# A change to a kernel

A Trainium2 kernel in raw Bass. Each change is traced through the code before it is run; then its result is given, and at the end why.

## The inputs

From the reference program:

~~~python
kernel_name = 'mk_conv_preact_d2_conv_nchw1024_r2_dc38d5'
_drawn_inputs = setup_inputs
def setup_inputs(seed: int=0):
    np.random.seed(seed)
    _w = jnp.asarray
    def _rec_inputs():
        import jax
        import jax.numpy as jnp
        _gk = jax.random.key(seed)
        x = -0.000125 + 0.9999 * jax.random.normal(jax.random.fold_in(_gk, 1), (8, 512, 32, 32), jnp.float32)
        return x
    x = _rec_inputs()
    def _L0_conv_setup():
        import jax, jax.numpy as jnp
        import numpy as np
        CS = 5
        PAD = CS // 2
        EPS = 1e-12
        key = jax.random.key(seed)
        k1, k2, k3 = jax.random.split(key, 3)
        B, C, H, W = (8, 512, 32, 32)
        OC, INC = (512, C + CS * CS)
        feature = jax.random.normal(k1, (B, C, H, W), dtype=jnp.float32)
        conv_w = jax.random.normal(k2, (OC, INC), dtype=jnp.float32) * 0.02
        conv_b = jax.random.normal(k3, (OC,), dtype=jnp.float32) * 0.02
        return {'feature': feature, 'conv_w': conv_w, 'conv_b': conv_b}
    _L0_conv_all = _L0_conv_setup()
    _L0_conv_in = {k: v for k, v in _L0_conv_all.items() if k in ('conv_w', 'conv_b')}
    del _L0_conv_all
    def _L1_conv_setup():
        import jax, jax.numpy as jnp
        import numpy as np
        K = 5
        PAD = K // 2
        EPS = 1e-12
        key = jax.random.key(seed)
        k1, k2, k3 = jax.random.split(key, 3)
        b, c, h, w = (8, 512, 32, 32)
        out_ch = 512
        feature = jax.random.normal(k1, (b, c, h, w), dtype=jnp.float32)
        conv_w = jax.random.normal(k2, (out_ch, c + K * K), dtype=jnp.float32) * 0.02
        conv_b = jax.random.normal(k3, (out_ch,), dtype=jnp.float32) * 0.02
        return {'feature': feature, 'conv_w': conv_w, 'conv_b': conv_b}
    _L1_conv_all = _L1_conv_setup()
    _L1_conv_in = {k: v for k, v in _L1_conv_all.items() if k in ('conv_w', 'conv_b')}
    del _L1_conv_all
    return {'x': x, 'L0_conv_conv_w': _L0_conv_in['conv_w'], 'L0_conv_conv_b': _L0_conv_in['conv_b'], 'L1_conv_conv_w': _L1_conv_in['conv_w'], 'L1_conv_conv_b': _L1_conv_in['conv_b']}
def setup_inputs(seed=0):
    import zlib
    import numpy as np
    out = dict(_drawn_inputs(seed))
    spreads = {}
    factors = {'L0_conv_conv_b': 4.569, 'L1_conv_conv_b': 4.788}
    for name, (base, spread) in spreads.items():
        noise = np.random.default_rng([zlib.crc32(name.encode()), seed]).standard_normal(out[name].shape)
        drawn = base * np.exp(spread * noise) if base else spread * noise
        out[name] = jnp.asarray(drawn.astype(out[name].dtype))
    for name, factor in factors.items():
        out[name] = (out[name] * factor).astype(out[name].dtype)
    return out
~~~

## The kernel

This version passes the check below. Parts that the changes do not touch are left out, as marked.

~~~python
from contextlib import ExitStack
import concourse.bass as bass
from concourse import mybir
ALU = mybir.AluOpType
ACT = mybir.ActivationFunctionType
AX = mybir.AxisListType
F32 = mybir.dt.float32
F16 = mybir.dt.float16
I32 = mybir.dt.int32
P = 128
HALF = 512
BATCHES, LAYERS = 8, 2
UNITS = BATCHES * LAYERS
TEAM = 4
RING = 4
XRING = 5
V_SCALE = 256.0
W_SCALE = 1024.0
def unit_layer(u):
    return u // TEAM % LAYERS
def unit_batch(u):
    return u // (LAYERS * TEAM) * TEAM + u % TEAM
ORDER = [(unit_layer(u), unit_batch(u)) for u in range(UNITS)]
assert sorted(ORDER) == [(l, b) for l in range(LAYERS) for b in range(BATCHES)]
def build(nc, x, w0, b0, w1, b1, out):
    B, C, HI, WI = x.shape
    PIX = HI * WI
    KT = C // P
    CI = w0.shape[1]
    S = 5
    R = S // 2
    NS = S * S
    GROUP = C // 32
    TR, TC = 8, 16
    DOWN, ACROSS = HI // TR, WI // TC
    BLOCKS = DOWN * ACROSS
    BR, BC = TR + 2 * R, TC + 2 * R
    BAND = BR * BC
    PAIRS = DOWN
# ... lines 40 to 44 left out
    RN_ROW = NS
    BACK = NS + 1
    NROWS = BACK + NS
    HALVES = 2
    FOLD = BLOCKS // HALVES
    H_PART = 64
# ... lines 51 to 59 left out
    ROWS_SZ = (NS + 1) * PSZ + S * A_PITCH
    WL_PITCH = BLOCKS * BAND + 4
    HL_PITCH = TC * (WL_PITCH + 1) - BC
# ... lines 63 to 68 stand in the diff
    biases = (b0, b1)
    x_v = x.rearrange("b (t p) h w -> b p t (h w)", p=P)
    out_v = out.rearrange("b (t p) h w -> b p t (h w)", p=P)
    ctx = ExitStack()
    with ctx:
        def sb(name, shape, dt):
            return ctx.enter_context(nc.sbuf_tensor(name, shape, dt))
        def ps(name, shape, dt):
            return ctx.enter_context(nc.psum_tensor(name, shape, dt))
        def sem(name):
            return ctx.enter_context(nc.semaphore(name))
        band_dram = nc.dram_tensor("band_dram", (2, GSZ), F32)
        rows_dram = nc.dram_tensor("rows_dram", (2, ROWS_SZ), F32)
        xs = sb("xs", [P, XRING, KT, PIX], F32)
        opnd = sb("opnd", [P, RING, 2, KT, PIX], F16)
        wh = sb("wh", [P, LAYERS, KT, C], F16)
        strips = sb("strips", [P, KT, ACROSS, HI * TC], F16)
        whh = sb("whh", [P, LAYERS, KT, C], F16)
        wl = sb("wl", [P, LAYERS, KT, C], F16)
        wvol = sb("wvol", [P, LAYERS, C], F16)
        vol = sb("vol", [P, 2, PIX], F16)
        v2 = sb("v2", [P, 2, PIX], F32)
# ... lines 91 to 100 left out
        act_out = sb("act_out", [P, 2, HALF], F32)
        ident = sb("ident", [P, P], F32)
        avg = sb("avg", [P, P], F32)
        stats = sb("stats", [P, KT, 2, BN], F32)
        mv = sb("mv", [P, KT, 2], F32)
        gmv = sb("gmv", [P, KT, 2], F32)
# ... lines 107 to 117 left out
        wmax = sb("wmax", [P, LAYERS, KT], F32)
        wup = sb("wup", [P, LAYERS, KT], F32)
        wdown = sb("wdown", [P, LAYERS, KT], F32)
        bias = sb("bias", [P, LAYERS, KT], F32)
# ... lines 122 to 136 stand in the diff
        w_low = sem("w_low")
        bn_step = sem("bn_step")
        group_avg = sem("group_avg")
        gn_step = sem("gn_step")
        gn_root = sem("gn_root")
        high = sem("high")
        twice = sem("twice")
        low = sem("low")
        stripped = sem("stripped")
        gram = sem("gram")
        band_sb = sem("band_sb")
# ... lines 148 to 152 left out
        rows_a = sem("rows_a")
# ... lines 154 to 156 left out
        corr_step = sem("corr_step")
        vol_in = sem("vol_in")
        conv = sem("conv")
        relu = sem("relu")
        x_sum = sem("x_sum")
        CONSTS = 10
        BN_STEPS = KT + KT + 2
        GN_STEPS = 11
        RN_STEPS = 8
# ... lines 166 to 172 stand in the diff
            if value > 0:
                eng.wait_ge(s, value)
        def ring_slot(b):
            return b % XRING
        def valid(u):
            return 0 <= u < UNITS
        def image(a):
            return a.rearrange("p (h w) -> p h w", w=WI)
        def framed(a):
            return a.rearrange("p (h w) -> p h w", w=PW)
        def held_rows(p):
            return max(p * TR - R, 0), min((p + 1) * TR + R, HI)
        def gram_at(u, p):
# ... lines 186 to 205 stand in the diff
            arrived = mirror_in if k >= EARLY else first_mirror_in
            base = k % 2 * ROWS_SZ
            run = QRUN - 2 * R
            rn_row = base + RN_ROW * PSZ
# ... lines 210 to 235 left out
        @block.sync
        def _(sp):
            def load(b):
# ... lines 239 to 247 stand in the diff
                    for t in tiles:
                        sp.wait_ge(x_sum, GROUPS * u + 2 * t + 2)
                        sp.dma_start(out_v[b, :, t, :], xs[:, ring_slot(b), t, :]).then_inc(x_out[t], 16)
            def tiles_in(u):
                b = unit_batch(u) + XRING if valid(u) and unit_layer(u) == 1 else BATCHES
                if b < BATCHES:
                    for t in range(KT):
                        sp.wait_ge(x_out[t], 16 * (b - XRING + 1))
                        sp.dma_start(xs[:, ring_slot(b), t, :], x_v[b, :, t, :]).then_inc(x_in[ring_slot(b)][t], 16)
            def band_through_dram(k):
# ... lines 258 to 265 left out
                for h in range(HALVES):
                    src = bass.AP(band_dram, q * GSZ + h * FOLD * BAND,
                                  [[WL_PITCH + 1, P], [BAND, FOLD], [1, REACH]])
                    sp.dma_start(skew[:, h:BLOCKS:HALVES, :], src).then_inc(skew_in, 16)
            def rows_to_dram(k):
                sp.wait_ge(rows_a, k + 1)
                wait(sp, corr_step, CORR_STEPS * (k - 1))
                base = k % 2 * ROWS_SZ
                for h in range(HALVES):
                    top = base + h * HALF_PSZ
                    at, n = h * H_PART, slice(h * (FRAME - HALF_PSZ), h * (FRAME - HALF_PSZ) + HALF_PSZ)
                    sp.dma_start(bass.AP(rows_dram, top, [[PSZ, NS + 1], [1, HALF_PSZ]]),
# ... lines 278 to 308 stand in the diff
        def _(pool):
            pool.memset(avg[:, :], 1.0 / GROUP).then_inc(const_step, 1)
            pool.memset(ident[:, :], 0.0).then_inc(const_step, 1)
            pool.wait_ge(const_step, 2)
            avg_v = avg[:, :].rearrange("p (g c) -> p g c", c=GROUP)
# ... lines 314 to 323 left out
            pool.memset(band[:, :, :], 0.0).then_inc(const_step, 1)
            pool.memset(vol[:, :, :], 0.0).then_inc(const_step, 1)
            pool.memset(wvol[:, :, :], 0.0).then_inc(const_step, 1)
# ... lines 327 to 334 stand in the diff
                    pool.wait_ge(w_high, W_HIGHS * l + t + 1)
                    pool.tensor_scalar(whh[:, l, t, :], wh[:, l, t, :], 0.5, 1.0, ALU.mult, ALU.mult
                                       ).then_inc(w_half, 1)
# ... lines 338 to 369 stand in the diff
                c0 = 0 if c == 0 else WI - HELD
                at = c * HALF // 2
                return pe.matmul(gram_at(u, p)[:, at:at + HELD * (r1 - r0)],
                                 strips[:, t, c, p * P:(p + 1) * P],
                                 image(opnd[:, u % RING, part, t, :])[:, r0:r1, c0:c0 + HELD],
                                 start=(t == 0 and part == 0 and (u > 0 or c == 0)),
                                 stop=(t == KT - 1 and part == 1 and (u > 0 or c == 1)))
            def first_products():
                for t in range(KT):
                    pe.wait_ge(high, t + 1)
                    pe.wait_ge(stripped, t + 1)
                    pe.wait_ge(low, t + 1)
                    for p in range(PAIRS):
                        for c in range(ACROSS):
                            for part in range(2):
                                last = product(0, p, c, t, part)
                        if t == KT - 1:
                            last.then_inc(gram, 1)
            def products(u, p):
                if p == 0:
                    pe.wait_ge(high, KT * (u + 1))
# ... lines 391 to 406 stand in the diff
                for m in range(KT):
                    cols = slice(n * P, (n + 1) * P) if n < KT else slice(C, CI)
                    last = pe.transpose(bank[0:cols.stop - cols.start, m * P:(m + 1) * P],
                                        w_raw[l][:, m, cols], ident[:, :])
# ... lines 411 to 479 stand in the diff
                    job = group_of(k, j)
                    if job is None:
# ... lines 482 to 494 stand in the diff
            act.activation(carrier[:, 0:1], ident[:, 0:1], ACT.Sqrt)
            def high_weights(l, n):
# ... lines 497 to 502 stand in the diff
                                   ).then_inc(w_high, 1)
            def deviations(u):
                act.wait_ge(gn_step, GN_STEPS * u + 4)
                act.activation(gstd[:, :], gvar[:, :], ACT.Sqrt).then_inc(gn_root, 1)
            def norm_tile(u, t):
                if t == 0:
                    act.wait_ge(gn_step, GN_STEPS * (u + 1))
# ... lines 510 to 517 stand in the diff
                if p == 0:
                    wait(act, band_out, 16 * PAIRS * u)
                r0, r1 = held_rows(p)
                bp, gp = band[:, p, :], gram_at(u, p)
                dst = bass.AP(bp.tensor, bp.offset + (r0 - (p * TR - R)) * BC + R,
                              [list(bp.ap[0]), [BAND - R, ACROSS], [BC, r1 - r0], [1, HELD]])
                src = bass.AP(gp.tensor, gp.offset,
                              [list(gp.ap[0]), [HALF // 2, ACROSS], [HELD, r1 - r0], [1, HELD]])
                act.activation(dst, src, ACT.Copy).then_inc(band_sb, 1)
            def lengths(u):
                act.wait_ge(rn_step, RN_STEPS * u + 1)
                act.activation(nrm[:, :], nsq[:, :], ACT.Sqrt).then_inc(rn_root, 1)
            def rows_out_of_psum(u):
# ... lines 531 to 594 stand in the diff
                    if valid(k + 1):
                        deviations(k + 1)
                    band_out_of_psum(k, 1)
                    if valid(k + 1):
                        norm_tile(k + 1, 0)
                    band_out_of_psum(k, 2)
                    band_out_of_psum(k, 3)
                    if valid(k + 1):
                        double_tile(k + 1, 0)
# ... lines 604 to 610 stand in the diff
                        double_tile(k + 1, j + 1)
                    if j == NORM_AT and valid(k):
                        lengths(k)
                    if j == TURN_AT and valid(k):
# ... lines 615 to 621 stand in the diff
                b = unit_batch(u)
                if unit_layer(u) == 0:
                    dve.wait_ge(x_in[ring_slot(b)][t], 16 * (b // XRING + 1))
                else:
                    dve.wait_ge(x_sum, GROUPS * (u - TEAM) + 2 * t + 2)
                for h in range(2):
                    last = dve.bn_stats(stats[:, t, h, :], xs[:, ring_slot(b), t, h * HALF:(h + 1) * HALF])
                last.then_inc(bn_step, 1)
            def stats_done(u):
                base = BN_STEPS * u
                wait(dve, group_avg, u)
                dve.wait_ge(bn_step, base + KT)
                for t in range(KT):
                    dve.bn_aggr(mv[:, t, :], stats[:, t, :, :].rearrange("p h s -> p (h s)")).then_inc(bn_step, 1)
                dve.wait_ge(bn_step, base + 2 * KT)
                dve.tensor_tensor(gtmp[:, :], mv[:, :, 0], mv[:, :, 0], ALU.mult).then_inc(bn_step, 1)
                dve.wait_ge(bn_step, base + 2 * KT + 1)
                dve.tensor_tensor(mv[:, :, 1], mv[:, :, 1], gtmp[:, :], ALU.add).then_inc(bn_step, 1)
# ... lines 640 to 646 stand in the diff
                dve.wait_ge(gn_step, base + 2)
                dve.tensor_tensor(gvar[:, :], gmv[:, :, 1], gtmp[:, :], ALU.subtract).then_inc(gn_step, 1)
                dve.wait_ge(gn_step, base + 3)
                dve.tensor_scalar(gvar[:, :], gvar[:, :], 0.0, 1e-5, ALU.max, ALU.add).then_inc(gn_step, 1)
                dve.wait_ge(gn_root, u + 1)
                dve.reciprocal(grs[:, :], gstd[:, :]).then_inc(gn_step, 1)
                dve.wait_ge(gn_step, base + 5)
                dve.tensor_tensor(gtmp[:, :], grs[:, :], grs[:, :], ALU.mult).then_inc(gn_step, 1)
                dve.wait_ge(gn_step, base + 6)
# ... lines 656 to 659 left out
                wait(dve, high, KT * u)
                dve.scalar_tensor_tensor(out=affine[:, 0, 0, :], in0=grs[:, :], scalar=V_SCALE, in1=gtmp[:, :],
                                         op0=ALU.mult, op1=ALU.mult).then_inc(gn_step, 1)
                dve.wait_ge(gn_step, base + 9)
                dve.scalar_tensor_tensor(out=affine[:, 0, 1, :], in0=gmv[:, :, 0], scalar=-1.0,
                                         in1=affine[:, 0, 0, :], op0=ALU.mult, op1=ALU.mult).then_inc(gn_step, 1)
                dve.wait_ge(gn_step, base + 10)
                dve.tensor_scalar(affine[:, 1, :, :], affine[:, 0, :, :], 2.0, None, ALU.mult).then_inc(gn_step, 1)
            def low_tile(u, t):
# ... lines 669 to 675 stand in the diff
                dve.tensor_copy(strips[:, t, :, :].rearrange("p c (h w) -> p c h w", w=TC),
                                opnd[:, u % RING, 0, t, :].rearrange("p (h c w) -> p c h w", c=ACROSS, w=TC)
                                ).then_inc(stripped, 1)
            def correlation(k):
                base = CORR_STEPS * k
                o, m, far, near = (framed(a[:, :])[:, :, 0:WI] for a in (own, mirror, rn_far, rn_own))
                total = image(corr[:, :])
                wait_views(dve, k)
                dve.tensor_tensor(m, m, near, ALU.mult).then_inc(corr_step, 1)
                dve.tensor_tensor(o, o, far, ALU.mult).then_inc(corr_step, 1)
                dve.wait_ge(corr_step, base + 2)
                dve.tensor_tensor(total, o, m, ALU.add).then_inc(corr_step, 1)
                dve.wait_ge(corr_step, base + 3)
                wait(dve, vol_in, 16 * VOL_PARTS * k)
                dve.tensor_scalar(corr_h[:, 0, :], corr[:, :], V_SCALE / 2, None, ALU.mult).then_inc(corr_step, 1)
                dve.wait_ge(corr_step, base + 4)
                dve.scalar_tensor_tensor(out=corr_h[:, 1, :], in0=corr[:, :], scalar=V_SCALE / 2,
                                         in1=corr_h[:, 0, :], op0=ALU.mult, op1=ALU.subtract).then_inc(corr_step, 1)
            def neighbours(k):
                base = RN_STEPS * k
                dve.wait_ge(skew_in, 32 * (k + 1))
                dve.tensor_scalar(nsq[:, :], skew[:, :, CENTRE], (V_SCALE * 1e-12) ** 2, None, ALU.max
                                  ).then_inc(rn_step, 1)
                dve.wait_ge(rn_root, k + 1)
                dve.reciprocal(rn0[:, :], nrm[:, :]).then_inc(rn_step, 1)
                dve.wait_ge(rn_step, base + 2)
                dve.tensor_tensor(rtmp[:, :], rn0[:, :], rn0[:, :], ALU.mult).then_inc(rn_step, 1)
                dve.wait_ge(rn_step, base + 3)
                dve.tensor_tensor(rtmp[:, :], rtmp[:, :], nsq[:, :], ALU.mult).then_inc(rn_step, 1)
                dve.wait_ge(rn_step, base + 4)
                dve.tensor_scalar(rtmp[:, :], rtmp[:, :], -0.5, 1.5, ALU.mult, ALU.add).then_inc(rn_step, 1)
                dve.wait_ge(rn_step, base + 5)
                wait(dve, turned, k)
                dve.tensor_tensor(nbr[:, :, RN_ROW], rn0[:, :], rtmp[:, :], ALU.mult).then_inc(rn_step, 1)
                dve.wait_ge(rn_step, base + 6)
                sk, n = skew[:, :, :], nbr[:, :, :]
                scale = bass.AP(n.tensor, n.offset + RN_ROW, [list(n.ap[0]), [H_PART, BLOCKS], [0, S], [0, S]])
                for at, first, step_ in ((0, 0, 1), (BACK, REACH - 1, -1)):
                    src = bass.AP(sk.tensor, sk.offset + first,
                                  [list(sk.ap[0]), [REACH, BLOCKS], [step_, S], [step_ * BC, S]])
                    dst = bass.AP(n.tensor, n.offset + at, [list(n.ap[0]), [H_PART, BLOCKS], [S, S], [1, S]])
# ... lines 717 to 735 stand in the diff
                    dve.tensor_tensor(wl[:, l, n, :], w_turned_at(l, n), wh[:, l, n, :], ALU.subtract
                                      ).then_inc(w_low, 1)
                    return
                dve.wait_ge(w_high, W_HIGHS * (l + 1))
                dve.tensor_tensor(wvol[64:64 + NS, l, :], w_turned_at(l, n)[0:NS, :], wvol[0:NS, l, :],
                                  ALU.subtract).then_inc(w_low, 1)
            def added(u, g):
                m, n = g // 2, g % 2
# ... lines 744 to 765 stand in the diff
            for t in range(KT):
# ... lines 767 to 808 stand in the diff
                if valid(k + 1):
                    for t in range(2):
                        low_tile(k + 1, t)
                        strip_tile(k + 1, t)
# ... lines 813 to 819 stand in the diff
                    if j in (1, 2) and valid(k + 1):
                        low_tile(k + 1, j + 1)
                    if valid(k + 1):
                        for t in {1: (2,), 3: (3,)}.get(j, ()):
                            strip_tile(k + 1, t)
# ... lines 825 to 837 stand in the diff
    import concourse.bacc as _bacc
    from concourse import mybir as _mybir
# ... lines 840 to 851 left out
~~~

## The check

Each version is built for the chip and then run in the instruction-level simulator with its race detector on. The run must end, and the outputs must be finite and agree with the reference within bounds. A version can fail by a data race, a semaphore race, a deadlock, NaN or inf, wrong values, a read of memory that it has not written, or a refusal by the build. The simulator fills memory that was never written with NaN and refuses most reads of bytes that still belong to an earlier tile.

## Change 1, to the kernel above

~~~diff
--- before.py
+++ after.py
@@ -63,6 +63,7 @@
     GSZ = TR * HL_PITCH + TC
     HELD = TC + R
     GROUPS = 2 * KT
+    BANKS = 5
     BN = 6
     assert (B, UNITS) == (BATCHES, B * LAYERS) and BAND * 2 <= HALF and ACROSS == 2 and TR * TC == P
     weights = (w0, w1)
@@ -122,15 +123,17 @@
         w_raw = [a[:, 0:KT * CI].rearrange("p (t n) -> p t n", t=KT) for a in (
             opnd[:, RING - 1, :, :, :].rearrange("p a t n -> p (a t n)").bitcast(F32),
             xs[:, XRING - 1, :, :].rearrange("p t n -> p (t n)"))]
-        conv_ps = ps("conv_ps", [P, 4, HALF], F32)
+        conv_ps = ps("conv_ps", [P, BANKS, HALF], F32)
         gram_ps = ps("gram_ps", [P, 2, HALF], F32)
-        turn_ps = ps("turn_ps", [P, 2, HALF], F32)
+        turn_ps = ps("turn_ps", [P, HALF], F32)
         const_step = sem("const_step")
-        w_in = [sem(f"w_in{l}") for l in range(LAYERS)]
+        w_in = [[sem(f"w_in{l}_{m}") for m in range(KT)] for l in range(LAYERS)]
+        bias_in = [sem(f"bias_in{l}") for l in range(LAYERS)]
         x_in = [[sem(f"x_in{q}_{t}") for t in range(KT)] for q in range(XRING)]
         x_out = [sem(f"x_out{t}") for t in range(KT)]
         w_step = sem("w_step")
         w_scaled = sem("w_scaled")
+        w_scaled_act = sem("w_scaled_act")
         w_turned = sem("w_turned")
         w_high = sem("w_high")
         w_half = sem("w_half")
@@ -166,7 +169,7 @@
         CORR_STEPS = 5
         VOL_PARTS = 3
         VIEWS = 3 + QUARTERS
-        W_STEPS = 5
+        W_STEPS = KT + 5
         W_HIGHS = KT + 2
         W_LOWS = KT + 1
         def wait(eng, s, value):
@@ -186,20 +189,28 @@
             return conv_ps[:, p, :] if u == 0 else gram_ps[:, p % 2, :]
         def w_turned_at(l, n):
             if l == 0:
-                return gram_ps[:, n, :] if n < 2 else conv_ps[:, n - 2, :]
+                return gram_ps[:, n, :] if n < 2 else conv_ps[:, 6 - n, :]
             return gram_ps[:, n % 2, :]
+        def conv_at(u, g):
+            return conv_ps[:, (GROUPS * u + g + PAIRS) % BANKS, :]
+        def v2_at(u, t):
+            return xs[:, TEAM - 1, t - 2, :] if u < 2 and t >= 2 else v2[:, t % 2, :]
+        def v2_free(u, t):
+            if u < 2:
+                return KT * (u - 1) + t + 1
+            return KT + t + 1 if u == 2 and t < 2 else KT * u + t - 1
         STEADY = 3
-        SLOTS = UNITS + 2
-        TURN_AT = 6
+        SLOTS = UNITS + 1
+        TURN_AT = 5
         NORM_AT = 2
-        W1_MAX_SLOT, W1_SLOT, W1_AT = 3, 4, 3
+        W1_MAX_SLOT, W1_SLOT, W1_AT = 2, 3, 2
         V2_ON_POOL = (0, 1, 2)
-        HOLD = 1
         EARLY = 2
-        W_ON_POOL = (range(KT), range(KT))
+        def first_group(k):
+            return min(max(7 * k - 1, GROUPS * (k - 1)), GROUPS * UNITS)
         def group_of(k, j):
-            u = k - 2 if j < 4 else k - 1
-            return (u, (j + 4) % GROUPS) if valid(u) and u > 0 else None
+            i = first_group(k) + j
+            return divmod(i, GROUPS) if i < first_group(k + 1) else None
         def views_from_dram(eng, k):
             eng.wait_ge(rows_out, 64 * (k + 1))
             wait(eng, corr_step, CORR_STEPS * k)
@@ -239,9 +250,11 @@
                 for t in range(KT):
                     sp.dma_start(xs[:, ring_slot(b), t, :], x_v[b, :, t, :]).then_inc(x_in[ring_slot(b)][t], 16)
             def load_weights(l):
-                sp.dma_start(w_raw[l], weights[l].rearrange("(t p) c -> p t c", p=P)).then_inc(w_in[l], 16)
+                for m in range(KT):
+                    sp.dma_start(w_raw[l][:, m, :], weights[l][m * P:(m + 1) * P, :]).then_inc(w_in[l][m], 16)
+            def load_bias(l):
                 with nc.allow_non_contiguous_dma(reason="512 bias values, once"):
-                    sp.dma_start(bias[:, l, :], biases[l].rearrange("(t p) -> p t", p=P)).then_inc(w_in[l], 16)
+                    sp.dma_start(bias[:, l, :], biases[l].rearrange("(t p) -> p t", p=P)).then_inc(bias_in[l], 16)
             def tiles_out(u, tiles):
                 if valid(u) and unit_layer(u) == 1:
                     b = unit_batch(u)
@@ -278,31 +291,35 @@
                                  rows[at:at + NS + 1, n]).then_inc(rows_out, 16)
                     sp.dma_start(bass.AP(rows_dram, top + (NS + 1) * PSZ, [[A_PITCH, S], [B_PITCH, S], [1, HALF_PSZ]]),
                                  rows[at + BACK:at + NROWS, n]).then_inc(rows_out, 16)
+            load_weights(0)
             load(0)
-            load_weights(0)
+            load_bias(0)
             load(1)
+            load(2)
+            load_bias(1)
+            load_weights(1)
             band_through_dram(0)
-            load(2)
             rows_to_dram(0)
             views_from_dram(sp, 0)
+            sp.wait_ge(low, 2 * KT)
+            load(TEAM - 1)
             band_through_dram(1)
-            load(3)
             rows_to_dram(1)
             views_from_dram(sp, 1)
             band_through_dram(2)
-            load_weights(1)
             rows_to_dram(2)
             for k in range(STEADY, SLOTS):
-                tiles_out(k - 2, (0, 1))
+                tiles_out(k - 2, (1, 2, 3))
                 if valid(k):
                     band_through_dram(k)
-                tiles_out(k - 2, (2, 3))
+                tiles_out(k - 1, (0,))
                 tiles_in(k - 2)
                 if k == W1_SLOT:
                     sp.wait_ge(w_turned, LAYERS * (KT + 1))
                     load(TEAM)
                 if valid(k):
                     rows_to_dram(k)
+            tiles_out(UNITS - 1, (1, 2, 3))
             for t in range(KT):
                 sp.wait_ge(x_out[t], 16 * BATCHES)
         @block.gpsimd
@@ -327,8 +344,8 @@
             pool.memset(nbr[:, :, NROWS:H_PART], 0.0).then_inc(const_step, 1)
             def scaled_weights(l):
                 pool.wait_ge(w_step, W_STEPS * (l + 1))
-                for m in W_ON_POOL[l]:
-                    pool.tensor_scalar(w_raw[l][:, m, :], w_raw[l][:, m, :], wup[:, l, m:m + 1], W_SCALE,
+                for m in range(KT if l else 2):
+                    pool.tensor_scalar(w_raw[l][:, m, :], w_raw[l][:, m, :], wup[:, l, m:m + 1], 1.0,
                                        ALU.mult, ALU.mult).then_inc(w_scaled, 1)
             def half_weights(l):
                 for t in range(KT):
@@ -338,32 +355,31 @@
             def double_tiles(u, tiles):
                 pool.wait_ge(gn_step, GN_STEPS * (u + 1))
                 for t in tiles:
-                    wait(pool, low, KT * u + t - 1)
-                    pool.tensor_scalar(v2[:, t % 2, :], xs[:, ring_slot(unit_batch(u)), t, :],
+                    wait(pool, low, v2_free(u, t))
+                    pool.tensor_scalar(v2_at(u, t), xs[:, ring_slot(unit_batch(u)), t, :],
                                        affine[:, 1, 0, t:t + 1], affine[:, 1, 1, t:t + 1], ALU.mult, ALU.add
                                        ).then_inc(twice, 1)
+            scaled_weights(0)
             double_tiles(0, range(KT))
-            scaled_weights(0)
-            half_weights(0)
             double_tiles(1, range(KT))
             volume_in(pool, 0)
             double_tiles(2, range(KT))
             volume_in(pool, 1)
             for k in range(EARLY, UNITS):
+                if k == W1_MAX_SLOT:
+                    scaled_weights(1)
                 if k == W1_SLOT:
                     half_weights(1)
                 views_from_dram(pool, k)
-                if k == W1_MAX_SLOT:
-                    scaled_weights(1)
                 volume_in(pool, k)
         @block.tensor
         def _(pe):
             pe.wait_ge(const_step, CONSTS)
             def average(u):
                 pe.wait_ge(bn_step, BN_STEPS * (u + 1))
-                if u > 0:
-                    pe.wait_ge(gn_step, GN_STEPS * (u - 1) + 1)
-                pe.matmul(turn_ps[:, 1, 0:2 * KT], avg[:, :], mv[:, :, :].rearrange("p t s -> p (t s)"),
+                if u > 1:
+                    pe.wait_ge(rows_a, u - 1)
+                pe.matmul(turn_ps[:, 0:2 * KT], avg[:, :], mv[:, :, :].rearrange("p t s -> p (t s)"),
                           start=True, stop=True).then_inc(group_avg, 1)
             def product(u, p, c, t, part):
                 r0, r1 = held_rows(p)
@@ -391,16 +407,17 @@
                     pe.wait_ge(low, KT * (u + 1))
                     pe.wait_ge(stripped, KT * (u + 1))
                 pe.wait_ge(band_sb, PAIRS * u + p - 1)
+                if u == W1_SLOT + 1:
+                    pe.wait_ge(w_low, W_LOWS * LAYERS)
                 for c in range(ACROSS):
                     for t in range(KT):
                         for part in range(2):
                             last = product(u, p, c, t, part)
                 last.then_inc(gram, 1)
             def turn_weights(l, n):
-                pe.wait_ge(w_scaled, KT * (l + 1))
+                pe.wait_ge(w_scaled_act, 2)
+                pe.wait_ge(w_scaled, KT * l + 2)
                 bank = w_turned_at(l, n)
-                if l == 0 and n >= 2:
-                    pe.wait_ge(band_sb, n - 1)
                 if l == 1:
                     pe.wait_ge(band_sb, PAIRS * (W1_SLOT + 1))
                     pe.wait_ge(w_low, W_LOWS + max(n - 1, 0))
@@ -411,69 +428,80 @@
                 last.then_inc(w_turned, 1)
             def turn(u):
                 pe.wait_ge(rn_step, RN_STEPS * (u + 1))
-                wait(pe, rows_a, u)
+                pe.wait_ge(gn_step, GN_STEPS * min(u + 1, UNITS - 1) + 1)
                 both = nbr[:, :, :].rearrange("p (i h) n -> p i (h n)", h=HALVES)
                 for i in range(FOLD):
                     at = i % ACROSS * TC
-                    last = pe.transpose(image(turn_ps[0:H_PART + NROWS, 0, :])[:, i // ACROSS * TR:(i // ACROSS + 1) * TR,
+                    last = pe.transpose(image(turn_ps[0:H_PART + NROWS, :])[:, i // ACROSS * TR:(i // ACROSS + 1) * TR,
                                                                               at:at + TC],
                                         both[:, i, 0:H_PART + NROWS], ident[:, :])
                 last.then_inc(turned, 1)
             def channels(u, g):
                 l, m, n = unit_layer(u), g // 2, g % 2
-                wait(pe, relu, GROUPS * u + g - 3)
+                wait(pe, relu, GROUPS * u + g + 1 - BANKS)
+                if u == 0 and g < BANKS:
+                    wait(pe, band_sb, g)
                 for t in range(KT):
                     for w, part in ((wh, 0), (wl, 0), (whh, 1)):
-                        pe.matmul(conv_ps[:, g % 4, :], w[:, l, t, m * P:(m + 1) * P],
+                        pe.matmul(conv_at(u, g), w[:, l, t, m * P:(m + 1) * P],
                                   opnd[:, u % RING, part, t, n * HALF:(n + 1) * HALF],
                                   start=(t == 0 and w is wh), stop=False)
             def volume(u, g):
                 l, m, n = unit_layer(u), g // 2, g % 2
                 if g == 0:
                     pe.wait_ge(vol_in, 16 * VOL_PARTS * (u + 1))
-                pe.matmul(conv_ps[:, g % 4, :], wvol[0:96, l, m * P:(m + 1) * P],
+                pe.matmul(conv_at(u, g), wvol[0:96, l, m * P:(m + 1) * P],
                           vol[0:96, u % 2, n * HALF:(n + 1) * HALF], start=False, stop=True).then_inc(conv, 1)
-            average(0)
-            first_products()
+            def whole_group(u, g):
+                channels(u, g)
+                if g >= BANKS:
+                    volume(u, g)
+                if g == BANKS - 1:
+                    for h in range(BANKS):
+                        volume(u, h)
             for n in range(KT + 1):
                 turn_weights(0, n)
+            average(0)
+            pe.wait_ge(w_high, W_HIGHS)
+            pe.wait_ge(w_low, W_LOWS)
+            pe.wait_ge(w_half, KT)
+            first_products()
+            for g in range(2):
+                channels(0, g)
             average(1)
-            pe.wait_ge(w_half, KT)
-            pe.wait_ge(w_low, KT)
-            channels(0, 0)
-            turn(0)
-            channels(0, 1)
-            pe.wait_ge(w_low, W_LOWS)
             for g in range(2, 4):
                 channels(0, g)
+            turn(0)
+            channels(0, 4)
             for p in range(PAIRS):
                 products(1, p)
+            for g in range(BANKS):
+                volume(0, g)
+            whole_group(0, 5)
             average(2)
-            for g in range(4):
-                volume(0, g)
-            for g in range(4, GROUPS):
-                channels(0, g)
-                volume(0, g)
+            for g in range(6, GROUPS):
+                whole_group(0, g)
+            channels(1, 0)
             turn(1)
+            for g in range(1, 4):
+                channels(1, g)
             for p in range(PAIRS):
                 products(2, p)
                 if p == 1:
                     average(3)
+            for g in range(4, GROUPS):
+                whole_group(1, g)
+            turn(2)
             for g in range(4):
-                channels(1, g)
-            for g in range(4):
-                volume(1, g)
-            turn(2)
+                whole_group(2, g)
             for k in range(STEADY, SLOTS):
                 if valid(k):
-                    if k == W1_SLOT + 1:
-                        pe.wait_ge(w_low, W_LOWS * LAYERS)
                     for p in range(PAIRS):
                         products(k, p)
                         if p == 1 and valid(k + 1):
                             average(k + 1)
                 for j in range(GROUPS):
-                    if k == W1_SLOT and j >= W1_AT:
+                    if k == W1_SLOT and W1_AT <= j <= W1_AT + KT:
                         turn_weights(1, j - W1_AT)
                     if j == TURN_AT and valid(k):
                         turn(k)
@@ -482,13 +510,9 @@
                         continue
                     u, g = job
                     if u == TEAM and g == 0:
+                        pe.wait_ge(w_low, W_LOWS * LAYERS)
                         pe.wait_ge(w_half, KT * LAYERS)
-                    channels(u, g)
-                    if g == HOLD:
-                        for h in range(HOLD):
-                            volume(u, h)
-                    if g >= HOLD:
-                        volume(u, g)
+                    whole_group(u, g)
         @block.scalar
         def _(act):
             act.wait_ge(const_step, CONSTS)
@@ -497,6 +521,9 @@
                 act.wait_ge(w_turned, (KT + 1) * l + n + 1)
                 if n < KT:
                     act.activation(wh[:, l, n, :], w_turned_at(l, n), ACT.Copy).then_inc(w_high, 1)
+                    if l == 0:
+                        act.wait_ge(w_high, n + 1)
+                        act.activation(whh[:, l, n, :], wh[:, l, n, :], ACT.Copy, scale=0.5).then_inc(w_half, 1)
                     return
                 for at in (0, 32):
                     act.activation(wvol[at:at + NS, l, :], w_turned_at(l, n)[0:NS, :], ACT.Copy
@@ -510,8 +537,8 @@
                 act.activation(opnd[:, u % RING, 0, t, :], xs[:, ring_slot(unit_batch(u)), t, :], ACT.Identity,
                                bias=affine[:, 0, 1, t:t + 1], scale=affine[:, 0, 0, t:t + 1]).then_inc(high, 1)
             def double_tile(u, t):
-                wait(act, low, KT * u + t - 1)
-                act.activation(v2[:, t % 2, :], xs[:, ring_slot(unit_batch(u)), t, :], ACT.Identity,
+                wait(act, low, v2_free(u, t))
+                act.activation(v2_at(u, t), xs[:, ring_slot(unit_batch(u)), t, :], ACT.Identity,
                                bias=affine[:, 1, 1, t:t + 1], scale=affine[:, 1, 0, t:t + 1]).then_inc(twice, 1)
             def band_out_of_psum(u, p):
                 act.wait_ge(gram, PAIRS * u + p + 1)
@@ -531,64 +558,63 @@
                 act.wait_ge(turned, u + 1)
                 wait(act, rows_out, 64 * u)
                 act.activation(framed(rows[:, :])[:, R:R + HI // HALVES, R:R + WI],
-                               image(turn_ps[0:H_PART + NROWS, 0, :]), ACT.Copy).then_inc(rows_a, 1)
+                               image(turn_ps[0:H_PART + NROWS, :]), ACT.Copy).then_inc(rows_a, 1)
             def rectified(u, g):
                 l, m = unit_layer(u), g // 2
+                if g == 0:
+                    act.wait_ge(bias_in[l], 16)
                 act.wait_ge(conv, GROUPS * u + g + 1)
                 wait(act, x_sum, GROUPS * u + g - 1)
-                act.activation(act_out[:, g % 2, :], conv_ps[:, g % 4, :], ACT.Relu,
+                act.activation(act_out[:, g % 2, :], conv_at(u, g), ACT.Relu,
                                bias=bias[:, l, m:m + 1], scale=wdown[:, l, m:m + 1]).then_inc(relu, 1)
+            act.wait_ge(w_step, W_STEPS)
+            for m in range(2, KT):
+                act.activation(w_raw[0][:, m, :], w_raw[0][:, m, :], ACT.Copy, scale=wup[:, 0, m:m + 1]
+                               ).then_inc(w_scaled_act, 1)
+            for n in range(KT + 1):
+                high_weights(0, n)
             deviations(0)
             for t in range(KT):
                 norm_tile(0, t)
             for p in range(PAIRS):
                 band_out_of_psum(0, p)
-            for n in range(KT + 1):
-                high_weights(0, n)
             deviations(1)
             norm_tile(1, 0)
             lengths(0)
-            norm_tile(1, 1)
+            for t in range(1, KT):
+                norm_tile(1, t)
             rows_out_of_psum(0)
-            for t in range(2, KT):
-                norm_tile(1, t)
-            band_out_of_psum(1, 0)
-            band_out_of_psum(1, 1)
+            for p in range(PAIRS):
+                band_out_of_psum(1, p)
+            for g in range(6):
+                rectified(0, g)
             deviations(2)
-            band_out_of_psum(1, 2)
-            norm_tile(2, 0)
-            band_out_of_psum(1, 3)
-            for g in range(2):
-                rectified(0, g)
-            norm_tile(2, 1)
-            for g in range(2, 4):
-                rectified(0, g)
-            norm_tile(2, 2)
+            for t in range(KT):
+                norm_tile(2, t)
+                if t < 2:
+                    rectified(0, 6 + t)
             lengths(1)
-            rectified(0, 4)
-            norm_tile(2, 3)
-            for g in range(5, GROUPS - 1):
-                rectified(0, g)
             rows_out_of_psum(1)
-            rectified(0, GROUPS - 1)
             band_out_of_psum(2, 0)
+            band_out_of_psum(2, 1)
             deviations(3)
-            band_out_of_psum(2, 1)
             norm_tile(3, 0)
             band_out_of_psum(2, 2)
             double_tile(3, 0)
             band_out_of_psum(2, 3)
+            for g in range(5):
+                rectified(1, g)
             norm_tile(3, 1)
             double_tile(3, 1)
+            rectified(1, 5)
             lengths(2)
-            for t in range(2, KT):
-                norm_tile(3, t)
-                double_tile(3, t)
-            for g in range(2):
-                rectified(1, g)
+            norm_tile(3, 2)
+            double_tile(3, 2)
+            rectified(1, 6)
+            norm_tile(3, 3)
+            double_tile(3, 3)
+            rectified(1, 7)
             rows_out_of_psum(2)
-            for g in range(2, 4):
-                rectified(1, g)
             for k in range(STEADY, SLOTS):
                 if valid(k):
                     band_out_of_psum(k, 0)
@@ -604,7 +630,7 @@
                         norm_tile(k + 1, 1)
                         double_tile(k + 1, 1)
                 for j in range(GROUPS):
-                    if k == W1_SLOT and j >= W1_AT:
+                    if k == W1_SLOT and W1_AT <= j <= W1_AT + KT:
                         high_weights(1, j - W1_AT)
                     if j in (1, 2) and valid(k + 1):
                         norm_tile(k + 1, j + 1)
@@ -615,7 +641,12 @@
                         rows_out_of_psum(k)
                     job = group_of(k, j)
                     if job is not None:
-                        rectified(*job)
+                        u, g = job
+                        if g >= BANKS:
+                            rectified(u, g)
+                        if g == BANKS - 1:
+                            for h in range(BANKS):
+                                rectified(u, h)
         @block.vector
         def _(dve):
             def stats_tile(u, t):
@@ -640,7 +671,7 @@
             def unit_affine(u):
                 base = GN_STEPS * u
                 dve.wait_ge(group_avg, u + 1)
-                dve.tensor_copy(gmv[:, :, :].rearrange("p t s -> p (t s)"), turn_ps[:, 1, 0:2 * KT]
+                dve.tensor_copy(gmv[:, :, :].rearrange("p t s -> p (t s)"), turn_ps[:, 0:2 * KT]
                                 ).then_inc(gn_step, 1)
                 dve.wait_ge(gn_step, base + 1)
                 dve.tensor_tensor(gtmp[:, :], gmv[:, :, 0], gmv[:, :, 0], ALU.mult).then_inc(gn_step, 1)
@@ -669,7 +700,7 @@
                 dve.wait_ge(high, KT * u + t + 1)
                 dve.wait_ge(twice, KT * u + t + 1)
                 dve.scalar_tensor_tensor(out=opnd[:, u % RING, 1, t, :], in0=opnd[:, u % RING, 0, t, :], scalar=-2.0,
-                                         in1=v2[:, t % 2, :], op0=ALU.mult, op1=ALU.add).then_inc(low, 1)
+                                         in1=v2_at(u, t), op0=ALU.mult, op1=ALU.add).then_inc(low, 1)
             def strip_tile(u, t):
                 wait(dve, gram, PAIRS * u)
                 dve.wait_ge(high, KT * u + t + 1)
@@ -717,19 +748,21 @@
                     dve.tensor_tensor(dst, src, scale, ALU.mult).then_inc(rn_step, 1)
             def scale_weights(l):
                 base = W_STEPS * l
-                dve.wait_ge(w_in[l], 32)
-                dve.tensor_reduce(wmax[:, l, :], w_raw[l], AX.X, ALU.max, apply_absolute_value=True
-                                  ).then_inc(w_step, 1)
-                dve.wait_ge(w_step, base + 1)
+                for m in range(KT):
+                    dve.wait_ge(w_in[l][m], 16)
+                    dve.tensor_reduce(wmax[:, l, m:m + 1], w_raw[l][:, m, :], AX.X, ALU.max,
+                                      apply_absolute_value=True).then_inc(w_step, 1)
+                dve.wait_ge(w_step, base + KT)
                 dve.tensor_scalar(wmax[:, l, :], wmax[:, l, :], 2.0 ** -100, 2.0 ** 100, ALU.max, ALU.min
                                   ).then_inc(w_step, 1)
-                dve.wait_ge(w_step, base + 2)
+                dve.wait_ge(w_step, base + KT + 1)
                 bits = wmax[:, l, :].bitcast(I32)
                 dve.tensor_scalar(bits, bits, 0x7F800000, None, ALU.bitwise_and).then_inc(w_step, 1)
-                dve.wait_ge(w_step, base + 3)
+                dve.wait_ge(w_step, base + KT + 2)
+                dve.tensor_scalar(wmax[:, l, :], wmax[:, l, :], 1.0 / W_SCALE, None, ALU.mult).then_inc(w_step, 1)
+                dve.wait_ge(w_step, base + KT + 3)
                 dve.reciprocal(wup[:, l, :], wmax[:, l, :]).then_inc(w_step, 1)
-                dve.tensor_scalar(wdown[:, l, :], wmax[:, l, :], 1.0 / (W_SCALE * V_SCALE), None, ALU.mult
-                                  ).then_inc(w_step, 1)
+                dve.tensor_scalar(wdown[:, l, :], wmax[:, l, :], 1.0 / V_SCALE, None, ALU.mult).then_inc(w_step, 1)
             def low_weights(l, n):
                 if n < KT:
                     dve.wait_ge(w_high, W_HIGHS * l + n + 1)
@@ -744,22 +777,26 @@
                 xt = xs[:, ring_slot(unit_batch(u)), m, n * HALF:(n + 1) * HALF]
                 dve.wait_ge(relu, GROUPS * u + g + 1)
                 dve.tensor_tensor(xt, xt, act_out[:, g % 2, :], ALU.add).then_inc(x_sum, 1)
-            for t in range(KT):
-                stats_tile(0, t)
+            scale_weights(0)
+            stats_tile(0, 0)
+            stats_tile(0, 1)
+            low_weights(0, 0)
+            low_weights(0, 1)
+            stats_tile(0, 2)
+            stats_tile(0, 3)
             stats_done(0)
+            low_weights(0, 2)
             unit_affine(0)
+            low_weights(0, 3)
+            low_weights(0, KT)
             for t in range(KT):
                 strip_tile(0, t)
                 low_tile(0, t)
-            scale_weights(0)
             for t in range(KT):
                 stats_tile(1, t)
             stats_done(1)
-            for n in range(KT):
-                low_weights(0, n)
             unit_affine(1)
             neighbours(0)
-            low_weights(0, KT)
             for t in range(KT):
                 strip_tile(1, t)
                 low_tile(1, t)
@@ -767,42 +804,42 @@
                 stats_tile(2, t)
             stats_done(2)
             correlation(0)
+            for g in range(5):
+                added(0, g)
             unit_affine(2)
-            strip_tile(2, 0)
-            low_tile(2, 0)
-            for g in range(2):
+            neighbours(1)
+            for t in range(KT):
+                strip_tile(2, t)
+                low_tile(2, t)
+                if t == 1:
+                    added(0, 5)
+            for g in range(6, GROUPS):
                 added(0, g)
-            strip_tile(2, 1)
-            low_tile(2, 1)
-            for g in range(2, 4):
-                added(0, g)
-            strip_tile(2, 2)
-            low_tile(2, 2)
-            neighbours(1)
-            added(0, 4)
-            strip_tile(2, 3)
-            low_tile(2, 3)
             for t in range(KT):
                 stats_tile(3, t)
-                if t == 1:
-                    for g in range(5, 7):
-                        added(0, g)
             stats_done(3)
-            added(0, 7)
+            correlation(1)
+            scale_weights(1)
             unit_affine(3)
+            for g in range(3):
+                added(1, g)
+            strip_tile(3, 0)
             low_tile(3, 0)
+            for g in range(3, 5):
+                added(1, g)
+            neighbours(2)
+            strip_tile(3, 1)
             low_tile(3, 1)
-            correlation(1)
-            neighbours(2)
+            added(1, 5)
+            strip_tile(3, 2)
             low_tile(3, 2)
+            added(1, 6)
+            strip_tile(3, 3)
             low_tile(3, 3)
-            for t in range(KT):
-                strip_tile(3, t)
+            added(1, 7)
             for t in range(KT):
                 stats_tile(4, t)
             stats_done(4)
-            for g in range(4):
-                added(1, g)
             for k in range(STEADY, SLOTS):
                 if valid(k + 1):
                     unit_affine(k + 1)
@@ -813,7 +850,7 @@
                 if valid(k - 1):
                     correlation(k - 1)
                 for j in range(GROUPS):
-                    if k == W1_SLOT and j >= W1_AT:
+                    if k == W1_SLOT and W1_AT <= j <= W1_AT + KT:
                         low_weights(1, j - W1_AT)
                     if j == NORM_AT and valid(k):
                         neighbours(k)
@@ -825,13 +862,16 @@
                     if valid(k + 2):
                         for t in {4: (0, 1), 5: (2,), 6: (3,)}.get(j, ()):
                             stats_tile(k + 2, t)
-                        if j == 7:
+                        if j == 6:
                             stats_done(k + 2)
                     job = group_of(k, j)
                     if job is not None:
-                        added(*job)
-                if k == W1_MAX_SLOT:
-                    scale_weights(1)
+                        u, g = job
+                        if g >= BANKS:
+                            added(u, g)
+                        if g == BANKS - 1:
+                            for h in range(BANKS):
+                                added(u, h)
 _INS = ['x', 'L0_conv_conv_w', 'L0_conv_conv_b', 'L1_conv_conv_w', 'L1_conv_conv_b']
 def kernel(**inputs):
     import numpy as _np
~~~

### Trace

1. The diff, in order.
 - Constants: BANKS = 5; conv_ps grows from 4 to 5 banks, turn_ps shrinks from 2 to 1, gram_ps keeps 2.
 - Semaphores: w_in splits per tile, bias_in and w_scaled_act are new, W_STEPS becomes KT + 5.
 - Helpers: w_turned_at, conv_at, v2_at, v2_free, first_group and group_of; SLOTS drops by one.
 - sync: weights load first, load(3) waits on low, output tiles are regrouped.
 - gpsimd: two weight tiles scaled early; v2 partly placed in xs slot 3.
 - tensor: new waits, whole_group, new prologue order.
 - scalar: weight scaling, whh, new prologue order of norm_tile, rectified and lengths.
 - vector: scale_weights per tile, new prologue order of added, neighbours, strip and low.

2. PSUM space: conv 5 + gram 2 + turn 1 = 8 banks of 2 KiB, exactly the 8 that the Trainium skill's PSUM page gives. SBUF gains no tensor, because v2_at borrows `xs[:, TEAM - 1, ...]`.

3. Bank sharing at the start. Layer-0 turned weights use gram 0, gram 1, and conv 4, 3, 2 for n = 2, 3, 4. Do the first products overwrite them? tensor waits `w_high` >= 6, `w_low` >= 5 and `w_half` >= 4 before first_products, so every reader is done. conv_at(0,g) is (g + 4) % 5: g = 0 takes bank 4, and g = 1..4 take 0..3, each with `wait(pe, band_sb, g)`. g = 5 returns to bank 4 under relu >= 1. These reuses are covered.

4. Weight steps: KT reduces, clamp, mask, multiply, reciprocal and wdown make 4 + 5 = 9 = W_STEPS. gpsimd scales m = 0, 1 and scalar m = 2, 3; turn_weights waits w_scaled >= 2 and w_scaled_act >= 2. For layer 1, w_scaled >= 4 + 2 = 6 equals 2 + 4 increments. wup now carries W_SCALE, and wdown = wmax / W_SCALE / V_SCALE, so the scale agrees with the earlier one.

5. v2: units 0 and 1 have four places. v2_free(1,t) = t + 1, v2_free(2,0) = 5, v2_free(2,2) = 9 and v2_free(3,0) = 11 each name the low that read the place last. load(3) overwrites xs slot 3 only after `low` >= 8. Closed by those counts.

6. turn_ps in one bank. average(1) waits for unit 1's bn_step, whose last steps vector issues after unit_affine(0), which itself waited for its gmv copy. turn(0) waits gn_step 12, the copy of unit 1. average(2) waits rows_a >= 1. Reads and writes of the bank alternate in order.

7. Can the prologue make progress to unit 1? sync waits `low` >= 8 before band_through_dram(1). low(1,*) needs neighbours(0), which needs band_through_dram(0) and lengths(0). scalar issues deviations(1), norm_tile(1,0), lengths(0), then the rest of norm_tile(1). None needs load(3). This part runs.

8. Then unit 0's groups. vector runs correlation(0), then `for g in range(5): added(0, g)`, leaving x_sum at 5. tensor runs volume(0,0..4), then whole_group(0,5) after relu >= 1, then average(2). scalar runs rectified(0,0..5); rectified(0,5) wants x_sum >= 4 and conv >= 6, both reached. unit_affine(2) follows with deviations(2). No stall to this point.

9. Next on scalar: `norm_tile(2, t)` with `if t < 2: rectified(0, 6 + t)`, and only after the loop `lengths(1)`. rectified(0,6) has `wait(act, x_sum, GROUPS * u + g - 1)` = 5: met. rectified(0,7) wants x_sum >= 6. Which instruction makes the sixth increment? Only added increments x_sum, by one, so it is added(0,5).

10. Where is added(0,5) on vector? After unit_affine(2) comes `neighbours(1)`, then the loop with strip_tile and low_tile, and `if t == 1: added(0, 5)`. neighbours(1) first waits skew_in >= 64, then `dve.wait_ge(rn_root, k + 1)`, that is rn_root >= 2. rn_root is incremented by lengths only: lengths(0) gave 1, and lengths(1) gives 2. lengths(1) stands behind rectified(0,7) in scalar's stream.

11. Is there a way out of this circle? scalar: rectified(0,7) waits x_sum 6, and lengths(1) is behind it. vector: neighbours(1) waits rn_root 2, and added(0,5) is behind it. Each stream is in order; the Trainium skill's PSUM page calls the ScalarE and VectorE queues strict FIFO, and a wait here is an instruction of its own stream. `wait` skips only values <= 0, and 6 is positive. act_out has two slots, so the wait of g - 1 = 6 for g = 7 is the usual one for slot reuse and not a miscount. No other engine increments either semaphore in the printed code. The two engines stop for ever, whatever the timing.

12. Remaining places, briefly. group_of starts at 20 for k = 3, 27 for k = 4, 48 for k = 7 and 128 for k = 17, so slots hold 7 or 8 jobs. The hand-written prologue covers groups 0..19 (units 0 and 1, plus four of unit 2), which agrees. The scalar prologue leaves the four groups of unit 2 to g = BANKS - 1. norm_tile(8) at slot 7 reuses opnd slot 0 after unit 4's groups have ended. The new scalar Copy with a [P,1] scale is an operand form that ACTIVATE takes by the Trainium skill's ScalarE page.

13. Weighing: no earlier race or refusal shows up in the printed lines. The circle of steps 9 to 11 is met on every schedule while unit 0's last groups are rectified, before any output is complete. The expected end is a deadlock between scalar at rectified(0,7) and vector in neighbours(1).

Verdict before the run: it deadlocks (chance of passing: 3 in 100).

### Result

The version deadlocked.

~~~text
DeadlockException: Deadlock detected!
simulate(): machine quiescent with 15 timeline(s) still parked — deadlock:
  Core 0: ACT waits for DVE, DVE waits for ACT.
  Core 0: ACT is stuck at I-3997 (Activation, kernel.py:568): x_sum (Sem165) is 5 and must be >= 6. DVE I-5051 (TensorTensor, kernel.py:779) would add 1, but comes 16 instructions after I-5025, where DVE is stuck; 122 more instructions would add to it.
~~~

## Trying a fix

Steps 9 to 11 found this: ACT stops in rectified(0,7), x_sum 5 against 6, with lengths(1) behind it; DVE stops in neighbours(1), with added(0,5) behind it. Issuing added(0,5) before unit_affine(2) breaks the circle. Separately, tiles_in(4) waits x_out[0] >= 16 with unit 5's store already in flight; tiles_in is moved before it.

~~~diff
--- before.py
+++ after.py
@@ -313,6 +313,6 @@
                 if valid(k):
                     band_through_dram(k)
+                tiles_in(k - 2)
                 tiles_out(k - 1, (0,))
-                tiles_in(k - 2)
                 if k == W1_SLOT:
                     sp.wait_ge(w_turned, LAYERS * (KT + 1))
@@ -805,5 +805,5 @@
             stats_done(2)
             correlation(0)
-            for g in range(5):
+            for g in range(6):
                 added(0, g)
             unit_affine(2)
@@ -812,6 +812,4 @@
                 strip_tile(2, t)
                 low_tile(2, t)
-                if t == 1:
-                    added(0, 5)
             for g in range(6, GROUPS):
                 added(0, g)
~~~

The sixth sum needs only rectified(0,5), which scalar issues before deviations(2) and tensor feeds before average(2). So x_sum reaches 6, rectified(0,7) ends, and lengths(1) frees neighbours(1). In sync, each x_out[0] wait then counts every store issued so far, and the next store comes after it. The recounted unit 1 and unit 2 prologue shows no second circle; the left-out lines and later slots, never reached by the failed run, remain the risk. Chance of passing: 80 in 100.

The patched version passed the check.

The run confirms the deadlock's cure. The change's layout is kept; only `added(0, 5)` loses its place between the strips, so `unit_affine(2)` now waits behind it. The failed run never reached the line of the swap of `tiles_in`. At k = 6 of the change, `tiles_out(5, (0,))` is issued before `tiles_in(4)` waits for `x_out[0]` >= 16. No printed line orders unit 5's increments after that wait. The swap puts unit 5's store after the wait. The patched version was not run on a chip.

## Why change 1 failed

The deciding rule comes from the code: each wait sits in an engine's in-order stream, and the Trainium skill's PSUM page calls these queues strict FIFO. In the kernel before the change, `lengths(1)` stood before `rectified(0, 4)`, and `neighbours(1)` before `added(0, 4)`, so neither engine held back what the other needed. A chip would hang too; not run.

The trace in hindsight. The forecast before the run was right, and steps 9 to 11 decided it. The message's "122 more" fits 128 - 5 - 1. Steps 7 and 8 rested partly on left-out lines of `band_through_dram` and the view waits; the result settles that the run got past them. The code later in the kernel was not reached by the failing run; the patched version, which passed the check, shows no fault there. Steps 1 and 12 did not take up the order of `tiles_out(k - 1, (0,))` and `tiles_in(k - 2)` in sync.

To carry over. When a software pipeline's prologue is reordered by hand, list each engine's new order side by side and check that every wait's increment does not stand, on its own engine, behind a wait that the first engine releases, directly or through other engines, only later in its own stream.
